# A change to a kernel

A Trainium2 kernel in raw Bass. Each change is traced through the code before it is run; then its result is given, and at the end why.

## The inputs

From the reference program:

~~~python
kernel_name = 'mk_adj_ffn_d1_adj_r2_f2d2fd'
~~~

The reference program's inputs, by name, type and shape:

~~~text
x: float32 [10000, 128]
adj: float32 [10000, 10000]
L0_gnn_item_feat: float32 [10000, 128]
L0_gnn_W_item: float32 [128, 128]
L0_gnn_b_item: float32 [128]
L0_gnn_W_user: float32 [128, 128]
L0_gnn_b_user: float32 [128]
L0_ffn_W_ih: float32 [512, 128]
L0_ffn_W_hh: float32 [512, 128]
L0_ffn_b_ih: float32 [512]
L0_ffn_b_hh: float32 [512]
L0_ffn_W_lin: float32 [2, 128]
L0_ffn_b_lin: float32 [2]
L0_ffn_fw_att: float32 [1, 128]
L0_ffn_bw_att: float32 [1, 128]
~~~

## The kernel

This version passes the check below. Parts that the changes do not touch are left out, as marked.

~~~python
from contextlib import ExitStack
import concourse.bass as bass
from concourse import mybir
P = 128
N = 10000
HID = 128
NB = 20
BW = N // NB
CH = N // P
TAIL = N - CH * P
PIECES = 20
SIZES = [CH // PIECES + (r < CH % PIECES) for r in range(PIECES)]
STARTS = [sum(SIZES[:r]) for r in range(PIECES)]
MAXC = max(SIZES)
RAW = 4
CUT = 4
HALF = 2
HALVES = 2 * PIECES
LAST = PIECES - 1
assert PIECES % RAW == 0 and HALVES % CUT == 0 and SIZES[LAST] < MAXC == 2 * HALF
SUB = 4
SW = BW // SUB
QUADS = (CH + 1 + 3) // 4
AHEAD = 3
PARTS = (0, 1, 4, 8, 12, 16, QUADS)
EPS = 1e-5
K = 250
L = N // K
W = L
STEPS = W + L
KG = K // 2
HL = L // 2
PAIRS = L // 2
SLOTS = K + 1
WHOLE = BW // L
assert BW - WHOLE * L == HL
OUTS = 25
OW = N // OUTS
HANDOVER_TOL = 2.0 ** -19
assert K * L == N and OW % L == 0 and L % 8 == 0 and OW >= 3 * L
Z_BANK = (0, 2)
T_BANK = (4, 5)
D_BANK = (6, 7)
AT = dict(relu=1, x1=2, bias=2, rows2=3, stats2=4, pair2=5, eps2=6, scale2=7, norm2=8, back2=9, out2=10,
          rows1=12, stats1=13, pair1=14, eps1=15, scale1=16, norm1=17, back1=18, out1=19,
          store=9, load=11, wx=10)
def program(nc, xT, itemT, adj_main, adj_tail, w_itemT, b_item, w_userT, b_user, w_ihT, w_hhT,
            b_ih, b_hh, w_linT, b_lin, fw, bw, out):
    f32 = mybir.dt.float32
    f32r = mybir.dt.float32r
    i32 = mybir.dt.int32
    ALU = mybir.AluOpType
    ACT = mybir.ActivationFunctionType
    ds = bass.ds
    x1_dram = nc.dram_tensor("x1_copy", (P, N), f32).ap()
    ctx = ExitStack()
    with ctx:
        def sb(name, shape, dt=f32, where=ctx):
            return where.enter_context(nc.sbuf_tensor(name, shape, dt))
        def pb(name, shape, where=ctx):
            return where.enter_context(nc.psum_tensor(name, shape, f32))
        def sem(name):
            return ctx.enter_context(nc.semaphore(name))
        u = sb("u", [P, L * SLOTS])
        centre = sb("centre", [P, P])
        ident = sb("ident", [P, P])
        ones = sb("ones", [P, P])
# ... lines 68 to 79 left out
        thr = sb("thr", [P, 1])
# ... lines 81 to 83 left out
        dfb = sb("dfb", [P, 1])
        mbw = sb("mbw", [P, 1])
        okmin = sb("okmin", [P, 1])
        flag = sb("flag", [P, 1], i32)
        total = sb("total", [P, 1])
        first = ExitStack()
# ... lines 90 to 115 left out
        x1 = sb("x1", [P, N])
        y = sb("y", [P, N])
        hist = sb("hist", [P, L, K])
        C = sb("C", [P, K])
# ... lines 120 to 125 left out
        gh = sb("gh", [P, 2, 2, K])
        mgh = sb("mgh", [P, 2, 2, K])
        run = sb("run", [P, 2, 2, K])
# ... lines 129 to 133 left out
        h_head = sb("h_head", [P, L])
        gh_head = sb("gh_head", [P, L])
        cum_head = sb("cum_head", [P, L + 1])
        y_head = sb("y_head", [P, L])
        cum = sb("cum", [P, K + 1])
        shift = sb("shift", [P, K])
        g_gt = sb("g_gt", [P, 4])
        g_fc = sb("g_fc", [P, 1])
        g_ig = sb("g_ig", [P, 1])
        g_tanh = sb("g_tanh", [P, 1])
        g_C = sb("g_C", [P, 1])
        g_H = sb("g_H", [P, 1])
        g_gh = sb("g_gh", [P, BW])
        g_cum = sb("g_cum", [P, BW + 1])
        psZ = pb("psZ", [P, 8, 512])
# ... lines 149 to 162 left out
        dfb_ready = sem("dfb_ready")
# ... lines 164 to 186 left out
        t0_ready = [sem("t0_a"), sem("t0_b")]
        t1_ready = [sem("t1_a"), sem("t1_b")]
# ... lines 189 to 197 left out
        head_steps = sem("head_steps")
        d_ready = sem("d_ready")
        gated = sem("gated")
        run_ready = sem("run_ready")
        run_reset = sem("run_reset")
        mgh_ready = sem("mgh_ready")
        run_c_ready = sem("run_c_ready")
        base_ready = sem("base_ready")
        own_ready = sem("own_ready")
        y_ready = sem("y_ready")
        check = sem("check")
        ok_sum = sem("ok_sum")
        flag_ready = sem("flag_ready")
        cum_ready = sem("cum_ready")
# ... lines 212 to 221 left out
        g_end = sem("g_end")
        g_restored = sem("g_restored")
        total_ready = sem("total_ready")
        shift_ready = sem("shift_ready")
        out_ready_v = sem("out_ready_v")
        out_ready_p = sem("out_ready_p")
        head_out = sem("head_out")
        out_done = sem("out_done")
        def cols(c0, n=1):
            return slice(c0 * BW, (c0 + n) * BW)
        def half_cols(r, h):
            n = HALF if h == 0 else SIZES[r] - HALF + (r == LAST)
            return n * BW, h * HALF * BW
        def by_pool(f):
            return f % 3 == 2
        def chunks_of(t, a, b):
            return t[:, a * L:b * L].rearrange("p (k l) -> p k l", l=L)
        def shift_of(a, b):
            return shift[:, a:b].unsqueeze(2).to_broadcast([P, b - a, L])
        def by_step(l0, l1, s0, s1):
            return u[:, :].rearrange("p (l s) -> p l s", s=SLOTS)[:, l0:l1, s0:s1]
        def zb(g, bank):
            return psZ[:, Z_BANK[g] + bank, 0:2 * KG]
        def tb(g, j, n=1):
            return psZ[:, T_BANK[g], j * KG:(j + n) * KG]
        def group(t, g):
            return t[:, g * KG:(g + 1) * KG]
        block = ctx.enter_context(nc.Block())
        @block.sync
        def _(sp):
            def load_items(i):
                c0, c1 = 4 * PARTS[i] * P, min(4 * PARTS[i + 1] * P, N)
                sp.dma_start(u[:, L + c0:L + c1], itemT[:, c0:c1]).then_inc(item_in[i], 16)
            load_items(0)
            load_items(1)
            def load_block(j, wait=True, move=True, prefetch=True, items={}):
                for r in range(PIECES):
                    if wait or r >= RAW:
                        sp.wait_ge(lo_ready, HALVES * j + 2 * (r - RAW + 1))
                    sp.dma_start(raw[:, r % RAW, 0:SIZES[r] * BW],
                                 adj_main[j, :, STARTS[r] * BW:(STARTS[r] + SIZES[r]) * BW])\
                        .then_inc(raw_in[r % RAW], 16)
                    if r == LAST:
                        sp.dma_start(raw[0:TAIL, r % RAW, SIZES[r] * BW:(SIZES[r] + 1) * BW], adj_tail[j])\
                            .then_inc(raw_in[r % RAW], 16)
                    for i in items.get(r, ()):
                        load_items(i)
                    if move and r == AT["store"]:
                        sp.wait_ge(x1_ready, j)
                        sp.dma_start(x1_dram[:, ds((j - 1) * BW, BW)], xb[:, (j + 1) % 2, :])\
                            .then_inc(x1_stored, 16)
                    if move and prefetch and r == AT["load"]:
                        sp.wait_ge(x1_stored, 16 * j)
                        sp.wait_ge(ln_rows, 2 * j + 1)
                        sp.dma_start(xb[:, (j + 1) % 2, :], xT[:, ds((j + 1) * BW, BW)]).then_inc(xb_in, 16)
            load_block(0, wait=False, move=False, items={0: (2,), 2: (3,), 3: (4, 5)})
            with nc.sync.Fori(1, NB - 1) as j:
                load_block(j)
            load_block(NB - 1, prefetch=False)
            sp.wait_ge(x1_ready, NB)
            sp.wait_ge(x1_stored, 16 * (NB - 1))
            sp.dma_start(x1_dram[:, cols(NB - 1)], xb[:, (NB - 1) % 2, :]).then_inc(x1_stored, 16)
            sp.wait_ge(x1_stored, 16 * NB)
            sp.wait_ge(u_ready, NB)
            sp.dma_start(x1[:, :], x1_dram).then_inc(x1_back, 16)
            by_v = by_p = 0
            for f in range(OUTS):
                if f == 0:
                    sp.wait_ge(head_out, 4)
                if by_pool(f):
                    by_p += 1
                    sp.wait_ge(out_ready_p, by_p)
                else:
                    by_v += 1
                    sp.wait_ge(out_ready_v, by_v)
                sp.dma_start(out[:, f * OW:(f + 1) * OW], y[:, f * OW:(f + 1) * OW]).then_inc(out_done, 16)
            sp.wait_ge(out_done, 16 * OUTS)
        @block.gpsimd
        def _(pool):
            pool.memset(ident[:, :], 0.0).then_inc(const_ready, 1)
            pool.memset(centre[:, :], -1.0 / HID).then_inc(const_ready, 1)
            pool.memset(ones[:, :], 1.0).then_inc(const_ready, 1)
            pool.memset(minus_half[:, :], -0.5).then_inc(const_ready, 1)
            pool.memset(inv_rows[:, :], 1.0 / HID).then_inc(const_ready, 1)
# ... lines 306 to 310 left out
            def inv_std(m):
                pool.wait_ge(ln_eps, m + 1)
                pool.tensor_tensor(rstd[:, :], var[:, :], minus_half[0:SW, :].to_broadcast([SW, SUB]),
                                   ALU.pow).then_inc(ln_rstd, 1)
# ... lines 315 to 336 left out
            def steps_of(t, i):
                return t[:, ds(2 * i, 2), :]
            def write_y(i, par):
                pool.wait_ge(run_c_ready, i + 1)
                pool.wait_ge(own_ready, i + 1)
                rows = y[:, :].rearrange("p (k l) -> p l k", l=L)[:, ds(2 * i, 2), :]
                pool.tensor_tensor(rows, own[:, par, :, :], run_c[:, par, :, :], ALU.add).then_inc(y_ready, 1)
            def sums(i, par, reset=False):
                pool.wait_ge(gated, i + 1)
                if reset:
                    pool.memset(run[:, par, 0, 0:3:2], 0.0).then_inc(run_reset, 1)
                    pool.wait_ge(run_reset, 1)
                pool.tensor_tensor(run[:, par, 1, :], run[:, par, 0, :], gh[:, par, 0, :], ALU.add)\
                    .then_inc(run_ready, 1)
                pool.wait_ge(run_ready, 2 * i + 2)
                if not (isinstance(i, int) and i == 0):
                    pool.wait_ge(run_c_ready, i)
                pool.tensor_tensor(run[:, 1 - par, 0, :], run[:, par, 1, :], gh[:, par, 1, :], ALU.add)\
                    .then_inc(run_ready, 1)
                if not (isinstance(i, int) and i == 0):
                    write_y(i - 1, 1 - par)
                rows = x1[:, :].rearrange("p (k l) -> p l k", l=L)[:, ds(2 * i, 2), :]
                pool.tensor_tensor(base[:, :, :], hist[:, ds(2 * i, 2), :], rows, ALU.add).then_inc(base_ready, 1)
                pool.wait_ge(base_ready, i + 1)
                pool.wait_ge(mgh_ready, i + 1)
                pool.tensor_tensor(own[:, par, :, :], base[:, :, :], mgh[:, par, :, :], ALU.add).then_inc(own_ready, 1)
                pool.wait_ge(own_ready, i + 1)
                pool.wait_ge(run_ready, 2 * i + 3)
            sums(0, 0)
            sums(1, 1)
            with nc.gpsimd.Fori(1, PAIRS // 4) as i:
                sums(2 * i, 0)
                sums(2 * i + 1, 1)
            pool.wait_ge(h_ready[0], W + HL)
            pool.tensor_copy(cap_h[:, 1:2], hist[:, HL - 1, 0:1]).then_inc(cap_h_ready, 1)
            pool.tensor_copy(cap_h[:, 0:1], hist[:, HL - 1, 2:3]).then_inc(cap_h_ready, 1)
            sums(PAIRS // 2, 0, reset=True)
            sums(PAIRS // 2 + 1, 1)
            with nc.gpsimd.Fori(PAIRS // 4 + 1, PAIRS // 2) as i:
                sums(2 * i, 0)
                sums(2 * i + 1, 1)
            write_y(PAIRS - 1, 1)
            pool.wait_ge(y_ready, PAIRS)
            pool.wait_ge(shift_ready, 1)
            for f in range(1, OUTS):
                if by_pool(f):
                    a, b = f * OW // L, (f + 1) * OW // L
                    pool.tensor_tensor(chunks_of(y, a, b), chunks_of(y, a, b), shift_of(a, b), ALU.add)\
                        .then_inc(out_ready_p, 1)
        @block.scalar
        def _(act):
            act.dma_start(wi[:, :], w_itemT).then_inc(wi_in, 16)
            act.dma_start(bi[:, :], b_item[0:1, :].to_broadcast([P, HID])).then_inc(wi_in, 16)
            act.dma_start(xb[:, 0, :], xT[:, cols(0)]).then_inc(x_in[0], 16)
            act.dma_start(wx[:, :], w_ihT).then_inc(wx_in, 16)
# ... lines 392 to 396 left out
            act.dma_start(wl[:, :], w_linT).then_inc(w_in, 16)
            act.dma_start(bl[:, :], b_lin[0:1, :].to_broadcast([P, 2])).then_inc(w_in, 16)
            act.dma_start(fwc[:, :], fw).then_inc(w_in, 16)
            act.dma_start(bwc[:, :], bw).then_inc(w_in, 16)
            act.dma_start(xb[:, 1, :], xT[:, cols(1)]).then_inc(x_in[1], 16)
            def relu(j):
                act.wait_ge(halves_done, HALVES * (j + 1))
                nc.scalar.activation(rl[:, :], psG[:, j % 2, 0:BW], ACT.Relu, bias=bu[:, 0:1])\
                    .then_inc(relu_done, 1)
            def normalise(m):
                act.wait_ge(ln_scale, m + 1)
                for s in range(SUB):
                    last = nc.scalar.activation(normed[0:SW, s * HID:(s + 1) * HID], psT[0:SW, s * HID:(s + 1) * HID],
                                                ACT.Identity, bias=shift_rows[:, s:s + 1], scale=rstd[:, s:s + 1])
                last.then_inc(ln_normed, 1)
            def out_v(m):
                act.wait_ge(ln_back, m + 1)
                nc.scalar.activation(v[:, :], psV[:, 0:BW], ACT.Copy).then_inc(v_ready, 1)
            def out_u(m, odd, pair):
                act.wait_ge(ln_back, m + 1)
                a, b = (HL, BW) if odd else (0, WHOLE * L)
                first = 1 + WHOLE + odd if odd else 1
                steps = u[:, :].rearrange("p (l s) -> p s l", s=SLOTS)
                nc.scalar.activation(steps[:, ds(first + 2 * BW // L * pair, WHOLE), :],
                                     psV[:, a:b].rearrange("p (s l) -> p s l", l=L), ACT.Copy, bias=1.0)
                half, a = (slice(HL, L), 0) if odd else (slice(0, HL), WHOLE * L)
                nc.scalar.activation(steps[:, ds(1 + WHOLE + 2 * BW // L * pair, 1), half],
                                     psV[:, a:a + HL].unsqueeze(1), ACT.Copy, bias=1.0).then_inc(u_ready, 1)
            def split_hi(j, r, h, wait=True):
                s = 2 * r + h
                n, at = half_cols(r, h)
                per_block = PIECES // RAW + (r % RAW == LAST % RAW)
                arrived = 16 * (per_block * j + r // RAW + 1 + (r == LAST))
                if h == 0:
                    act.wait_ge(raw_in[r % RAW], arrived)
                if wait or s >= CUT:
                    act.wait_ge(halves_done, HALVES * j + (s - CUT + 1))
                nc.scalar.activation(a_hi[:, s % CUT, 0:n], raw[:, r % RAW, at:at + n], ACT.Copy)\
                    .then_inc(hi_ready, 1)
# ... lines 436 to 453 left out
            def item_hi_part(q):
                act.wait_ge(item_sum, q + 1)
                n = min(4, CH + 1 - 4 * q) * HID
                src = u[:, L + 4 * q * P:L + 4 * q * P + n] if q < QUADS - 1 else sq[:, 0:n]
                nc.scalar.activation(item_hi[:, 4 * q * HID:4 * q * HID + n], src, ACT.Copy)\
                    .then_inc(item_hi_ready, 1)
# ... lines 460 to 469 left out
            def gates(n, g):
                act.wait_ge(z0_ready[g], n + 1)
                nc.scalar.activation(tb(g, 0, 2), zb(g, 0), ACT.Tanh).then_inc(t0_ready[g], 1)
                act.wait_ge(z1_ready[g], n + 1)
                nc.scalar.activation(go[:, g, :], zb(g, 1), ACT.Tanh).then_inc(t1_ready[g], 1)
            def cell_tanh(n, g):
                act.wait_ge(c_ready[g], n + 1)
                nc.scalar.activation(tb(g, 3), group(C, g), ACT.Tanh, scale=0.5).then_inc(th_ready[g], 1)
            def scale_gated(i, par):
                act.wait_ge(gated, i + 1)
                if not (isinstance(i, int) and i < 2):
                    act.wait_ge(own_ready, i - 1)
                nc.scalar.activation(mgh[:, par, :, :], gh[:, par, :, :], ACT.Copy, scale=mbw[:, 0:1])\
                    .then_inc(mgh_ready, 1)
            def scale_run(i, par):
                act.wait_ge(run_ready, 2 * i + 2)
                if not (isinstance(i, int) and i < 2):
                    act.wait_ge(y_ready, i - 1)
                nc.scalar.activation(run_c[:, par, :, :], run[:, par, :, :], ACT.Copy, scale=dfb[:, 0:1])\
                    .then_inc(run_c_ready, 1)
            def lstm(n, extra=None):
                gates(n, 0)
                gates(n, 1)
                cell_tanh(n, 0)
                if extra is not None:
                    extra()
                cell_tanh(n, 1)
            def lstm_pair(i, par):
                lstm(W + 2 * i + 3, lambda: scale_gated(i, par))
                lstm(W + 2 * i + 4, lambda: scale_run(i, par))
            act.wait_ge(u_ready, NB)
            act.wait_ge(dfb_ready, 1)
            with nc.scalar.Fori(0, W // 4) as i:
                for r in range(4):
# ... lines 504 to 507 left out
            lstm_pair(1, 1)
            with nc.scalar.Fori(1, PAIRS // 2 - 1) as i:
                lstm_pair(2 * i, 0)
                lstm_pair(2 * i + 1, 1)
            lstm(STEPS - 1, lambda: scale_gated(PAIRS - 2, 0))
            scale_run(PAIRS - 2, 0)
            scale_gated(PAIRS - 1, 1)
            scale_run(PAIRS - 1, 1)
            act.wait_ge(flag_ready, 1)
            redo = act.value_load(flag[0:1, 0:1], min_val=0, max_val=1)
            with act.If(redo > 0):
                with nc.scalar.Fori(0, N) as t:
                    act.wait_ge(g_z, t + 1)
                    nc.scalar.activation(g_gt[:, :], psZ[:, 0, 0:4], ACT.Tanh).then_inc(g_t, 1)
                    act.wait_ge(g_c, t + 1)
                    nc.scalar.activation(g_tanh[:, :], g_C[:, :], ACT.Tanh, scale=0.5).then_inc(g_th, 1)
        @block.tensor
        def _(pe):
            def to_rows(m, par):
                if not (isinstance(m, int) and m == 0):
                    pe.wait_ge(ln_normed, m)
                for s in range(SUB):
                    last = pe.transpose(psT[0:SW, s * HID:(s + 1) * HID], xb[:, par, s * SW:(s + 1) * SW], ident[:, :])
                last.then_inc(ln_rows, 1)
            def to_columns(m, reader=None, count=0):
                pe.wait_ge(ln_normed, m + 1)
                if reader is not None:
                    pe.wait_ge(reader, count)
                for s in range(SUB):
                    last = pe.transpose(psV[:, s * SW:(s + 1) * SW], normed[0:SW, s * HID:(s + 1) * HID],
                                        ident[0:SW, 0:SW])
                last.then_inc(ln_back, 1)
            def body(j, par, has2=True, has1=True, items=False):
                bank = psG[:, par, 0:BW]
                for r in range(PIECES):
# ... lines 543 to 610 left out
            def from_input(n, g, row, late=0, wait=True, alone=False):
                cols_in = u[:, ds(row * SLOTS + late + g * KG, KG)]
                for bank in range(2):
                    if wait:
                        pe.wait_ge((t0_ready, t1_ready)[bank][g], n)
                    for j in range(2):
                        q = 2 * bank + j
                        last = pe.matmul(zb(g, bank)[:, j * KG:(j + 1) * KG], wx[:, q * HID:(q + 1) * HID], cols_in,
                                         start=(j == 0), stop=alone, skip_group_check=True)
                    if alone:
                        last.then_inc((z0_ready, z1_ready)[bank][g], 1)
            def from_state(n, g, row):
                pe.wait_ge(h_ready[g], n)
                for bank in range(2):
                    for j in range(2):
                        q = 2 * bank + j
                        last = pe.matmul(zb(g, bank)[:, j * KG:(j + 1) * KG], wh[:, q * HID:(q + 1) * HID],
                                         hist[:, row, g * KG:(g + 1) * KG], start=False, stop=True,
                                         skip_group_check=True)
                    last.then_inc((z0_ready, z1_ready)[bank][g], 1)
            def logits(row, par, half):
                pe.matmul(psZ[:, D_BANK[par], half * K:(half + 1) * K], wd[:, :], hist[:, row, :],
                          start=True, stop=True).then_inc(d_ready, 1)
            def lstm(n, row, next_row, late=0):
                from_state(n, 0, row)
                from_state(n, 1, row)
                for g in range(2):
                    from_input(n + 1, g, next_row, late)
            def lstm_pair(i, par, more=True):
                for half in range(2):
                    n = W + 2 * i + half + 1
                    from_state(n, 0, 2 * i + half)
                    from_state(n, 1, 2 * i + half)
                    if half == 0 and not (isinstance(i, int) and i < 2):
                        pe.wait_ge(gated, i - 1)
                    logits(2 * i + half, par, half)
                    if more or half == 0:
                        for g in range(2):
                            from_input(n + 1, g, 2 * i + half + 2, 1)
# ... lines 650 to 667 left out
            pe.wait_ge(head_h, 1)
            pe.matmul(psZ[:, D_BANK[1], 0:L], wd[:, :], h_head[:, :], start=True, stop=True).then_inc(head_d, 1)
            lstm_pair(0, 0)
            pe.wait_ge(head_steps, 1)
            lstm_pair(1, 1)
            with nc.tensor.Fori(1, PAIRS // 4 - 1) as i:
# ... lines 674 to 678 left out
                lstm_pair(2 * i + 1, 1)
            lstm_pair(PAIRS - 2, 0)
            from_state(STEPS - 1, 0, L - 2)
            from_state(STEPS - 1, 1, L - 2)
            pe.wait_ge(gated, PAIRS - 2)
            logits(L - 2, 1, 0)
            pe.wait_ge(h_ready[0], STEPS)
            pe.wait_ge(h_ready[1], STEPS)
            logits(L - 1, 1, 1)
            pe.wait_ge(check, 5)
            pe.wait_ge(t0_ready[0], STEPS)
            pe.matmul(psZ[:, 0, 0:1], ones[:, :], okmin[:, :], start=True, stop=True).then_inc(ok_sum, 1)
            pe.wait_ge(flag_ready, 1)
            redo = pe.value_load(flag[0:1, 0:1], min_val=0, max_val=1)
            with pe.If(redo > 0):
                pe.wait_ge(g_restored, 2)
                with nc.tensor.Fori(0, K) as k:
                    with nc.tensor.Fori(0, L) as l:
                        pe.wait_ge(g_h, k * L + l + 1)
                        for q in range(4):
                            pe.matmul(psZ[:, 0, q:q + 1], wx[:, q * HID:(q + 1) * HID],
                                      u[:, ds(l * SLOTS + k + 1, 1)], start=True, stop=False)
                            last = pe.matmul(psZ[:, 0, q:q + 1], wh[:, q * HID:(q + 1) * HID], g_H[:, :],
                                             start=False, stop=True)
                        last.then_inc(g_z, 1)
                pe.wait_ge(g_hist, N)
                with nc.tensor.Fori(0, NB) as f:
# ... lines 706 to 709 left out
        def _(dve):
            def stats(m):
                dve.wait_ge(ln_rows, m + 1)
                for s in range(SUB):
                    dve.bn_stats(moments[:, s, :], psT[0:SW, s * HID:(s + 1) * HID]).then_inc(ln_moments, 1)
            def pair_up(m):
                dve.wait_ge(ln_moments, SUB * (m + 1))
                dve.tensor_tensor(mean_gap[:, :], moments[:, :, 1], moments[:, :, 4], ALU.subtract).then_inc(ln_pair, 1)
                dve.tensor_tensor(spread[:, :], moments[:, :, 2], moments[:, :, 5], ALU.add).then_inc(ln_pair, 1)
                dve.tensor_tensor(mean_sum[:, :], moments[:, :, 1], moments[:, :, 4], ALU.add).then_inc(ln_pair, 1)
            def eps(m):
                dve.wait_ge(ln_pair, 3 * (m + 1))
                dve.tensor_tensor(gap_sq[:, :], mean_gap[:, :], mean_gap[:, :], ALU.mult).then_inc(ln_terms, 1)
                dve.tensor_scalar(spread[:, :], spread[:, :], 1.0 / HID, EPS, ALU.mult, ALU.add).then_inc(ln_terms, 1)
                dve.wait_ge(ln_terms, 2 * (m + 1))
                dve.scalar_tensor_tensor(var[:, :], gap_sq[:, :], 0.25, spread[:, :], ALU.mult, ALU.add)\
                    .then_inc(ln_eps, 1)
            def row_scale(m):
                dve.wait_ge(ln_rstd, m + 1)
                dve.scalar_tensor_tensor(shift_rows[:, :], mean_sum[:, :], -0.5, rstd[:, :], ALU.mult, ALU.mult)\
                    .then_inc(ln_scale, 1)
            def add_relu(j):
                dve.wait_ge(relu_done, j + 1)
                dve.tensor_tensor(xb[:, j % 2, :], xb[:, j % 2, :], rl[:, :], ALU.add).then_inc(x1_ready, 1)
            def split_lo(j, r, h):
                s = 2 * r + h
                n, at = half_cols(r, h)
                dve.wait_ge(hi_ready, HALVES * j + s + 1)
                dve.tensor_tensor(a_lo[:, s % CUT, 0:n], raw[:, r % RAW, at:at + n],
                                  a_hi[:, s % CUT, 0:n].bitcast(f32), ALU.subtract).then_inc(lo_ready, 1)
# ... lines 740 to 757 left out
            def item_lo_part(q):
                n = min(4, CH + 1 - 4 * q)
                src = u[:, L + 4 * q * P:L + (4 * q + n) * P] if q < QUADS - 1 else sq[:, 0:n * HID]
                dve.wait_ge(item_hi_ready, q + 1)
                dve.tensor_tensor(item_lo[:, 4 * q * HID:(4 * q + n) * HID], src,
                                  item_hi[:, 4 * q * HID:(4 * q + n) * HID].bitcast(f32), ALU.subtract)\
                    .then_inc(item_ready, 1)
# ... lines 765 to 800 left out
            dve.wait_ge(wx_psum, 1)
            dve.tensor_scalar(wx[:, 0:2 * HID], psW[:, 0:2 * HID], 0.5, None, ALU.mult).then_inc(prep, 1)
            dve.tensor_scalar(wx[:, 2 * HID:3 * HID], psW[:, 2 * HID:3 * HID], 1.0, None, ALU.mult).then_inc(prep, 1)
            dve.tensor_scalar(wx[:, 3 * HID:4 * HID], psW[:, 3 * HID:4 * HID], 0.5, None, ALU.mult).then_inc(prep, 1)
            dve.wait_ge(w_in, 16 * 7)
            dve.tensor_scalar(wh[:, 0:2 * HID], wh[:, 0:2 * HID], 0.25, None, ALU.mult).then_inc(prep, 1)
            dve.tensor_scalar(wh[:, 2 * HID:3 * HID], wh[:, 2 * HID:3 * HID], 0.5, None, ALU.mult).then_inc(prep, 1)
            dve.tensor_scalar(wh[:, 3 * HID:4 * HID], wh[:, 3 * HID:4 * HID], 0.25, None, ALU.mult).then_inc(prep, 1)
            dve.tensor_tensor(wdc[:, :], wl[:, 1:2], wl[:, 0:1], ALU.subtract).then_inc(prep, 1)
            dve.tensor_tensor(thr0[:, :], bl[:, 0:1], bl[:, 1:2], ALU.subtract).then_inc(prep, 1)
            dve.tensor_scalar(hfw[:, :], fwc[:, :], 0.5, None, ALU.mult).then_inc(prep, 1)
            dve.tensor_scalar(mbw[:, :], bwc[:, :], -0.5, None, ALU.mult).then_inc(prep, 1)
            with nc.vector.Fori(1, NB - 1) as j:
                body(j)
# ... lines 815 to 818 left out
            eps(2 * NB - 1)
            row_scale(2 * NB - 1)
            dve.wait_ge(u_ready, NB)
            dve.memset(C[:, :], 0.0).then_inc(zeroed, 1)
            dve.wait_ge(prep, 12)
            dve.tensor_tensor(dfb[:, :], hfw[:, :], mbw[:, :], ALU.add).then_inc(dfb_ready, 1)
            dve.tensor_scalar(thr[:, :], thr0[:, :], 2.0, None, ALU.mult).then_inc(wd_ready, 1)
            dve.tensor_scalar(wd[:, :], ones[:, :], wdc[:, 0:1], None, ALU.mult).then_inc(wd_ready, 1)
            dve.wait_ge(zeroed, 1)
            def products(n, g):
                dve.wait_ge(t0_ready[g], n + 1)
                dve.scalar_tensor_tensor(tb(g, 2), tb(g, 1), 1.0, group(C, g), ALU.add, ALU.mult)\
                    .then_inc(parts[g], 1)
                dve.wait_ge(t1_ready[g], n + 1)
                dve.scalar_tensor_tensor(ig[:, g, :], tb(g, 0), 1.0, go[:, g, 0:KG], ALU.add, ALU.mult)\
                    .then_inc(parts[g], 1)
            def cell(n, g):
                dve.wait_ge(parts[g], 2 * n + 2)
                dve.scalar_tensor_tensor(group(C, g), tb(g, 2), 0.5, ig[:, g, :], ALU.mult, ALU.add)\
                    .then_inc(c_ready[g], 1)
            def state(n, g, row):
                dve.wait_ge(th_ready[g], n + 1)
                dve.scalar_tensor_tensor(hist[:, row, g * KG:(g + 1) * KG], go[:, g, KG:2 * KG], 1.0, tb(g, 3),
                                         ALU.add, ALU.mult).then_inc(h_ready[g], 1)
            def lstm(n, row):
                products(n, 0)
                cell(n, 0)
                products(n, 1)
                state(n, 0, row)
                cell(n, 1)
                state(n, 1, row)
            def gate(i, par):
                dve.wait_ge(d_ready, 2 * i + 2)
                if not (isinstance(i, int) and i < 2):
                    dve.wait_ge(run_ready, 2 * i - 1)
                    dve.wait_ge(mgh_ready, i - 1)
                d = psZ[:, D_BANK[par], 0:2 * K].rearrange("p (s k) -> p s k", k=K)
                dve.scalar_tensor_tensor(gh[:, par, :, :], d, thr[:, 0:1], hist[:, ds(2 * i, 2), :],
                                         ALU.is_gt, ALU.mult).then_inc(gated, 1)
            def lstm_pair(i, par):
                lstm(W + 2 * i + 2, 2 * i + 2)
                gate(i, par)
                lstm(W + 2 * i + 3, 2 * i + 3)
# ... lines 862 to 879 left out
            dve.tensor_tensor_scan(cum_head[:, 1:L + 1], gh_head[:, :], gh_head[:, :], cum_head[:, 0:1],
                                   ALU.add, ALU.bypass).then_inc(head_steps, 1)
            dve.scalar_tensor_tensor(y_head[:, :], gh_head[:, :], mbw[:, 0:1], h_head[:, :], ALU.mult, ALU.add)\
                .then_inc(head_steps, 1)
            lstm_pair(1, 1)
            dve.wait_ge(head_steps, 3)
            dve.scalar_tensor_tensor(y_head[:, :], cum_head[:, 0:L], dfb[:, 0:1], y_head[:, :], ALU.mult, ALU.add)\
                .then_inc(head_steps, 1)
            dve.tensor_copy(cum[:, 1:2], cum_head[:, L:L + 1]).then_inc(cum_ready, 1)
            dve.wait_ge(head_steps, 4)
            dve.tensor_tensor(y_head[:, :], y_head[:, :], x1_head[:, :], ALU.add).then_inc(head_steps, 1)
            with nc.vector.Fori(1, PAIRS // 4 - 1) as i:
                lstm_pair(2 * i, 0)
                lstm_pair(2 * i + 1, 1)
            lstm_pair(PAIRS // 2 - 2, 0)
            dve.wait_ge(c_ready[0], W + HL)
            dve.tensor_copy(cap_c[:, 1:2], C[:, 0:1]).then_inc(cap_ready, 1)
            dve.tensor_copy(cap_c[:, 0:1], C[:, 2:3]).then_inc(cap_ready, 1)
            lstm_pair(PAIRS // 2 - 1, 1)
            with nc.vector.Fori(PAIRS // 4, PAIRS // 2 - 1) as i:
                lstm_pair(2 * i, 0)
                lstm_pair(2 * i + 1, 1)
            dve.wait_ge(cap_h_ready, 3)
            lstm_pair(PAIRS - 2, 0)
            gate(PAIRS - 1, 1)
            dve.wait_ge(c_ready[0], STEPS)
            dve.wait_ge(c_ready[1], STEPS)
            dve.wait_ge(h_ready[0], STEPS)
            dve.wait_ge(h_ready[1], STEPS)
            dve.wait_ge(cap_ready, 3)
            dve.tensor_tensor(dif[:, 0:K - 1], hist[:, L - 1, 0:K - 1], cap_h[:, :], ALU.subtract).then_inc(check, 1)
            dve.tensor_tensor(dif[:, K - 1:], C[:, 0:K - 1], cap_c[:, :], ALU.subtract).then_inc(check, 1)
            dve.wait_ge(check, 2)
            dve.tensor_tensor(dif[:, :], dif[:, :], dif[:, :], ALU.mult).then_inc(check, 1)
            dve.wait_ge(check, 3)
            dve.tensor_scalar(dif[:, :], dif[:, :], HANDOVER_TOL ** 2, None, ALU.is_le).then_inc(check, 1)
            dve.wait_ge(check, 4)
            dve.tensor_reduce(okmin[:, :], dif[:, :], mybir.AxisListType.X, ALU.min).then_inc(check, 1)
            dve.wait_ge(run_ready, 2 * PAIRS + 1)
            dve.wait_ge(cum_ready, 1)
            dve.tensor_tensor(cum[:, 0:1], run[:, 0, 0, 1:2], cum[:, 1:2], ALU.add).then_inc(cum_ready, 1)
            dve.wait_ge(cum_ready, 2)
            dve.tensor_tensor(cum[:, 2:3], run[:, 0, 0, 0:1], cum[:, 0:1], ALU.add).then_inc(cum_ready, 1)
            dve.wait_ge(cum_ready, 3)
            dve.tensor_tensor_scan(cum[:, 3:K + 1], run[:, 0, 0, 2:K], run[:, 0, 0, 2:K], cum[:, 2:3],
                                   ALU.add, ALU.bypass).then_inc(cum_ready, 1)
            dve.wait_ge(cum_ready, 4)
            dve.wait_ge(ok_sum, 1)
            dve.tensor_scalar(flag[:, :], psZ[:, 0, 0:1], float(P) - 0.5, None, ALU.is_lt).then_inc(flag_ready, 1)
            dve.wait_ge(flag_ready, 1)
            redo = dve.value_load(flag[0:1, 0:1], min_val=0, max_val=1)
            with dve.If(redo > 0):
                dve.wait_ge(y_ready, PAIRS)
                dve.wait_ge(head_steps, 5)
                dve.tensor_copy(by_step(0, L, 1, 2), u_head[:, :]).then_inc(g_restored, 1)
                dve.tensor_copy(x1[:, 0:L], x1_head[:, :]).then_inc(g_restored, 1)
                dve.memset(g_C[:, :], 0.0).then_inc(g_restored, 1)
                dve.wait_ge(g_restored, 3)
                dve.memset(g_H[:, :], 0.0).then_inc(g_h, 1)
                with nc.vector.Fori(0, N) as t:
# ... lines 940 to 950 left out
                    dve.wait_ge(g_h, t + 2)
                    dve.tensor_copy(y[:, ds(t, 1)], g_H[:, :]).then_inc(g_hist, 1)
                dve.wait_ge(g_hist, N)
                dve.memset(g_cum[:, BW:BW + 1], 0.0).then_inc(g_out, 1)
                with nc.vector.Fori(0, NB) as f:
                    rows = y[:, ds(f * BW, BW)]
                    dve.wait_ge(g_out, 4 * f + 1)
                    dve.tensor_copy(g_cum[:, 0:1], g_cum[:, BW:BW + 1]).then_inc(g_out, 1)
                    dve.wait_ge(g_d, f + 1)
                    dve.scalar_tensor_tensor(g_gh[:, :], psZ[:, 2, 0:BW], thr[:, 0:1], rows, ALU.is_gt, ALU.mult)\
                        .then_inc(g_out, 1)
                    dve.wait_ge(g_out, 4 * f + 3)
                    dve.tensor_tensor_scan(g_cum[:, 1:BW + 1], g_gh[:, :], g_gh[:, :], g_cum[:, 0:1],
                                           ALU.add, ALU.bypass).then_inc(g_out, 1)
                    dve.scalar_tensor_tensor(rows, g_gh[:, :], mbw[:, 0:1], rows, ALU.mult, ALU.add)\
                        .then_inc(g_terms, 1)
                    dve.wait_ge(g_out, 4 * f + 4)
                    dve.wait_ge(g_terms, 2 * f + 1)
                    dve.scalar_tensor_tensor(rows, g_cum[:, 0:BW], dfb[:, 0:1], rows, ALU.mult, ALU.add)\
                        .then_inc(g_terms, 1)
                    dve.wait_ge(g_terms, 2 * f + 2)
                    dve.tensor_tensor(rows, rows, x1[:, ds(f * BW, BW)], ALU.add).then_inc(g_out, 1)
                dve.wait_ge(g_out, 4 * NB + 1)
                dve.memset(cum[:, 0:K], 0.0).then_inc(g_end, 1)
                dve.tensor_copy(cum[:, K:K + 1], g_cum[:, BW:BW + 1]).then_inc(g_end, 1)
                dve.tensor_copy(y_head[:, :], y[:, 0:L]).then_inc(g_end, 1)
                dve.wait_ge(g_end, 3)
                dve.tensor_copy(y[:, HL:L], y[:, 2 * L:2 * L + HL]).then_inc(g_end, 1)
                dve.wait_ge(g_end, 4)
            dve.scalar_tensor_tensor(total[:, :], cum[:, K:K + 1], -1.0, mbw[:, :], ALU.mult, ALU.mult)\
                .then_inc(total_ready, 1)
            dve.wait_ge(total_ready, 1)
            dve.tensor_scalar(shift[:, :], cum[:, 0:K], dfb[:, 0:1], total[:, 0:1], ALU.mult, ALU.add)\
                .then_inc(shift_ready, 1)
            dve.wait_ge(shift_ready, 1)
            dve.wait_ge(y_ready, PAIRS)
            dve.wait_ge(head_steps, 5)
            dve.tensor_scalar(y[:, 2 * L:2 * L + HL], y[:, HL:L], shift[:, 0:1], None, ALU.add).then_inc(head_out, 1)
            dve.tensor_scalar(y[:, 2 * L + HL:3 * L], y[:, 2 * L + HL:3 * L], shift[:, 2:3], None, ALU.add)\
                .then_inc(head_out, 1)
            dve.tensor_scalar(y[:, L:2 * L], y[:, L:2 * L], shift[:, 1:2], None, ALU.add).then_inc(head_out, 1)
            dve.wait_ge(head_out, 1)
            dve.tensor_scalar(y[:, 0:L], y_head[:, :], total[:, 0:1], None, ALU.add).then_inc(head_out, 1)
            for f in range(OUTS):
                if not by_pool(f):
                    a, b = max(f * OW // L, 3), (f + 1) * OW // L
                    dve.tensor_tensor(chunks_of(y, a, b), chunks_of(y, a, b), shift_of(a, b), ALU.add)\
                        .then_inc(out_ready_v, 1)
def kernel(x, adj, L0_gnn_item_feat, L0_gnn_W_item, L0_gnn_b_item, L0_gnn_W_user, L0_gnn_b_user,
           L0_ffn_W_ih, L0_ffn_W_hh, L0_ffn_b_ih, L0_ffn_b_hh, L0_ffn_W_lin, L0_ffn_b_lin,
           L0_ffn_fw_att, L0_ffn_bw_att):
    import numpy as np
    import concourse.bacc as bacc
    from concourse.bass_utils import run_bass_kernel_spmd
    adjT = np.asarray(adj).T
    main = adjT[:CH * P].reshape(CH, P, NB, BW).transpose(2, 1, 0, 3).reshape(NB, P, CH * BW)
    short = adjT[CH * P:].reshape(TAIL, NB, BW).transpose(1, 0, 2)
    host = [
        ("xT", np.asarray(x).T), ("itemT", np.asarray(L0_gnn_item_feat).T),
        ("adj_main", main), ("adj_tail", short),
        ("w_itemT", np.asarray(L0_gnn_W_item).T), ("b_item", np.asarray(L0_gnn_b_item).reshape(1, HID)),
        ("w_userT", np.asarray(L0_gnn_W_user).T), ("b_user", np.asarray(L0_gnn_b_user).reshape(HID, 1)),
        ("w_ihT", np.asarray(L0_ffn_W_ih).T), ("w_hhT", np.asarray(L0_ffn_W_hh).T),
        ("b_ih", np.asarray(L0_ffn_b_ih).reshape(1, 4 * HID)), ("b_hh", np.asarray(L0_ffn_b_hh).reshape(1, 4 * HID)),
        ("w_linT", np.asarray(L0_ffn_W_lin).T), ("b_lin", np.asarray(L0_ffn_b_lin).reshape(1, 2)),
        ("fw", np.asarray(L0_ffn_fw_att).reshape(HID, 1)), ("bw", np.asarray(L0_ffn_bw_att).reshape(HID, 1)),
    ]
    nc = bacc.Bacc("TRN2", target_bir_lowering=False, num_devices=1)
    arrays, args = {}, []
    for name, a in host:
        a = np.ascontiguousarray(a)
        arrays[f"in_{name}"] = a
        args.append(nc.dram_tensor(f"in_{name}", a.shape, mybir.dt.from_np(a.dtype), kind="ExternalInput").ap())
    out = nc.dram_tensor("out_0", (HID, N), mybir.dt.float32, kind="ExternalOutput").ap()
    program(nc, *args, out)
    r = run_bass_kernel_spmd(nc, [arrays], core_ids=[0])
    return np.ascontiguousarray(r.results[0]["out_0"].T)
~~~

## The check

Each version is built for the chip and then run in the instruction-level simulator with its race detector on. The run must end, and the outputs must be finite and agree with the reference within bounds. A version can fail by a data race, a semaphore race, a deadlock, NaN or inf, wrong values, a read of memory that it has not written, or a refusal by the build. The simulator fills memory that was never written with NaN and refuses most reads of bytes that still belong to an earlier tile. The race detector takes semaphore waits and drains, with what follows from them, as order. Queue order serves between TensorE's matmuls and transposes, except in the row-tile case below; on another engine it does not order a compute instruction's write after an earlier compute instruction's read, whatever the distance. It also counts as data races, when nothing orders them, two engines on one PSUM bank and 32-partition quadrant, reads included; two matmuls from different row tiles of one tiling mode into one bank and quadrant; and two Pool instructions in which different Q7 cores both read or both write the same 16 partitions, the cores being counted from each operand's start partition. A wait on an engine's compute instruction covers its earlier compute instructions. Most reads of SBUF or PSUM bytes last written under another tensor's name are refused, padding included.

## Change 1, to the kernel above

~~~diff
--- before.py
+++ after.py
@@ -41,6 +41,9 @@
 Z_BANK = (0, 2)
 T_BANK = (4, 5)
 D_BANK = (6, 7)
+SUM_BANK, TOT_BANK = (0, 3), 1
+SHIFT_BANK, OK_BANK = 4, 2
+CHECK_AFTER = 15
 AT = dict(relu=1, x1=2, bias=2, rows2=3, stats2=4, pair2=5, eps2=6, scale2=7, norm2=8, back2=9, out2=10,
           rows1=12, stats1=13, pair1=14, eps1=15, scale1=16, norm1=17, back1=18, out1=19,
           store=9, load=11, wx=10)
@@ -137,6 +140,7 @@
         y_head = sb("y_head", [P, L])
         cum = sb("cum", [P, K + 1])
         shift = sb("shift", [P, K])
+        dfd = sb("dfd", [P, P])
         g_gt = sb("g_gt", [P, 4])
         g_fc = sb("g_fc", [P, 1])
         g_ig = sb("g_ig", [P, 1])
@@ -226,6 +230,13 @@
         out_ready_v = sem("out_ready_v")
         out_ready_p = sem("out_ready_p")
         head_out = sem("head_out")
+        dfd_ready = sem("dfd_ready")
+        row_sums = sem("row_sums")
+        totals = sem("totals")
+        last_rows = sem("last_rows")
+        shift_sb_ready = sem("shift_sb_ready")
+        g_final = sem("g_final")
+        g_out_done = sem("g_out_done")
         out_done = sem("out_done")
         def cols(c0, n=1):
             return slice(c0 * BW, (c0 + n) * BW)
@@ -236,8 +247,10 @@
             return f % 3 == 2
         def chunks_of(t, a, b):
             return t[:, a * L:b * L].rearrange("p (k l) -> p k l", l=L)
-        def shift_of(a, b):
-            return shift[:, a:b].unsqueeze(2).to_broadcast([P, b - a, L])
+        def last_row(t, l):
+            return t[:, :].rearrange("p (k l) -> p k l", l=L)[:, :, l]
+        def shift_of(a, b, t=None):
+            return (shift if t is None else t)[:, a:b].unsqueeze(2).to_broadcast([P, b - a, L])
         def by_step(l0, l1, s0, s1):
             return u[:, :].rearrange("p (l s) -> p l s", s=SLOTS)[:, l0:l1, s0:s1]
         def zb(g, bank):
@@ -285,7 +298,7 @@
             sp.wait_ge(u_ready, NB)
             sp.dma_start(x1[:, :], x1_dram).then_inc(x1_back, 16)
             by_v = by_p = 0
-            for f in range(OUTS):
+            for f in (*range(1, OUTS), 0):
                 if f == 0:
                     sp.wait_ge(head_out, 4)
                 if by_pool(f):
@@ -372,12 +385,15 @@
             pool.tensor_copy(cap_h[:, 0:1], hist[:, HL - 1, 2:3]).then_inc(cap_h_ready, 1)
             sums(PAIRS // 2, 0, reset=True)
             sums(PAIRS // 2 + 1, 1)
-            with nc.gpsimd.Fori(PAIRS // 4 + 1, PAIRS // 2) as i:
+            with nc.gpsimd.Fori(PAIRS // 4 + 1, PAIRS // 2 - 1) as i:
                 sums(2 * i, 0)
                 sums(2 * i + 1, 1)
-            write_y(PAIRS - 1, 1)
-            pool.wait_ge(y_ready, PAIRS)
-            pool.wait_ge(shift_ready, 1)
+            sums(PAIRS - 2, 0)
+            pool.wait_ge(run_c_ready, PAIRS - 1)
+            write_y(PAIRS - 2, 0)
+            pool.wait_ge(y_ready, PAIRS - 1)
+            pool.wait_ge(last_rows, 2)
+            pool.wait_ge(shift_sb_ready, 1)
             for f in range(1, OUTS):
                 if by_pool(f):
                     a, b = f * OW // L, (f + 1) * OW // L
@@ -511,8 +527,9 @@
                 lstm_pair(2 * i + 1, 1)
             lstm(STEPS - 1, lambda: scale_gated(PAIRS - 2, 0))
             scale_run(PAIRS - 2, 0)
-            scale_gated(PAIRS - 1, 1)
-            scale_run(PAIRS - 1, 1)
+            act.wait_ge(total_ready, 1)
+            nc.scalar.activation(shift[:, :], cum[:, 0:K], ACT.Identity, scale=dfb[:, 0:1], bias=total[:, 0:1])\
+                .then_inc(shift_sb_ready, 1)
             act.wait_ge(flag_ready, 1)
             redo = act.value_load(flag[0:1, 0:1], min_val=0, max_val=1)
             with act.If(redo > 0):
@@ -521,6 +538,10 @@
                     nc.scalar.activation(g_gt[:, :], psZ[:, 0, 0:4], ACT.Tanh).then_inc(g_t, 1)
                     act.wait_ge(g_c, t + 1)
                     nc.scalar.activation(g_tanh[:, :], g_C[:, :], ACT.Tanh, scale=0.5).then_inc(g_th, 1)
+                with nc.scalar.Fori(0, OUTS) as f:
+                    act.wait_ge(g_final, f + 1)
+                    act.dma_start(out[:, ds(f * OW, OW)], y[:, ds(f * OW, OW)]).then_inc(g_out_done, 16)
+                act.wait_ge(g_out_done, 16 * OUTS)
         @block.tensor
         def _(pe):
             def to_rows(m, par):
@@ -682,12 +703,33 @@
             from_state(STEPS - 1, 1, L - 2)
             pe.wait_ge(gated, PAIRS - 2)
             logits(L - 2, 1, 0)
+            def add_up(w, columns, at, first=False, last=False):
+                return pe.matmul(psZ[:, SUM_BANK[at], 0:K], w[:, :], columns, start=first, stop=last,
+                                 skip_group_check=True)
+            def add_total(columns, first=False, last=False):
+                return pe.matmul(psZ[:, TOT_BANK, 0:K], ident[:, :], columns, start=first, stop=last)
+            pe.wait_ge(t1_ready[0], STEPS)
+            pe.wait_ge(t1_ready[1], STEPS)
+            pe.wait_ge(run_ready, 2 * PAIRS - 1)
+            add_up(ident, hist[:, L - 2, :], 0, first=True)
+            add_total(run[:, 1, 0, :], first=True)
             pe.wait_ge(h_ready[0], STEPS)
             pe.wait_ge(h_ready[1], STEPS)
-            logits(L - 1, 1, 1)
+            pe.wait_ge(gated, PAIRS - 1)
+            logits(L - 1, 0, 0)
+            pe.wait_ge(gated, PAIRS)
+            add_total(gh[:, 1, 0, :])
+            pe.wait_ge(dfd_ready, 1)
+            add_up(dfd, run[:, 1, 0, :], 0)
+            add_up(ident, last_row(x1, L - 2), 0, last=True).then_inc(row_sums, 1)
+            pe.wait_ge(gated, PAIRS + 1)
+            add_total(gh[:, 1, 1, :], last=True).then_inc(totals, 1)
+            add_up(ident, hist[:, L - 1, :], 1, first=True)
+            add_up(dfd, run[:, 1, 0, :], 1)
+            add_up(dfd, gh[:, 1, 0, :], 1)
+            add_up(ident, last_row(x1, L - 1), 1, last=True).then_inc(row_sums, 1)
             pe.wait_ge(check, 5)
-            pe.wait_ge(t0_ready[0], STEPS)
-            pe.matmul(psZ[:, 0, 0:1], ones[:, :], okmin[:, :], start=True, stop=True).then_inc(ok_sum, 1)
+            pe.matmul(psZ[:, OK_BANK, 0:1], ones[:, :], okmin[:, :], start=True, stop=True).then_inc(ok_sum, 1)
             pe.wait_ge(flag_ready, 1)
             redo = pe.value_load(flag[0:1, 0:1], min_val=0, max_val=1)
             with pe.If(redo > 0):
@@ -822,6 +864,8 @@
             dve.memset(C[:, :], 0.0).then_inc(zeroed, 1)
             dve.wait_ge(prep, 12)
             dve.tensor_tensor(dfb[:, :], hfw[:, :], mbw[:, :], ALU.add).then_inc(dfb_ready, 1)
+            dve.wait_ge(dfb_ready, 1)
+            dve.tensor_scalar(dfd[:, :], ident[:, :], dfb[:, 0:1], None, ALU.mult).then_inc(dfd_ready, 1)
             dve.tensor_scalar(thr[:, :], thr0[:, :], 2.0, None, ALU.mult).then_inc(wd_ready, 1)
             dve.tensor_scalar(wd[:, :], ones[:, :], wdc[:, 0:1], None, ALU.mult).then_inc(wd_ready, 1)
             dve.wait_ge(zeroed, 1)
@@ -901,7 +945,48 @@
                 lstm_pair(2 * i + 1, 1)
             dve.wait_ge(cap_h_ready, 3)
             lstm_pair(PAIRS - 2, 0)
-            gate(PAIRS - 1, 1)
+            def gate_row(half):
+                dve.scalar_tensor_tensor(gh[:, 1, half, :], psZ[:, D_BANK[1 - half], 0:K], thr[:, 0:1],
+                                         hist[:, L - 2 + half, :], ALU.is_gt, ALU.mult).then_inc(gated, 1)
+            def last_y(half):
+                dve.wait_ge(row_sums, half + 1)
+                dve.scalar_tensor_tensor(last_row(y, L - 2 + half), gh[:, 1, half, :], mbw[:, 0:1],
+                                         psZ[:, SUM_BANK[half], 0:K], ALU.mult, ALU.add)\
+                    .then_inc(last_rows, 1)
+            dve.wait_ge(d_ready, L - 1)
+            dve.wait_ge(run_ready, 2 * PAIRS - 3)
+            dve.wait_ge(mgh_ready, PAIRS - 2)
+            gate_row(0)
+            dve.wait_ge(d_ready, L)
+            gate_row(1)
+            last_y(0)
+            tot = psZ[:, TOT_BANK, :]
+            dve.wait_ge(totals, 1)
+            dve.wait_ge(cum_ready, 1)
+            dve.tensor_tensor(cum[:, 0:1], tot[:, 1:2], cum[:, 1:2], ALU.add).then_inc(cum_ready, 1)
+            dve.wait_ge(cum_ready, 2)
+            dve.tensor_tensor(cum[:, 2:3], tot[:, 0:1], cum[:, 0:1], ALU.add).then_inc(cum_ready, 1)
+            dve.wait_ge(cum_ready, 3)
+            dve.tensor_tensor_scan(cum[:, 3:K + 1], tot[:, 2:K], hist[:, 0, 2:K], cum[:, 2:3], ALU.add, ALU.bypass)\
+                .then_inc(cum_ready, 1)
+            last_y(1)
+            dve.wait_ge(cum_ready, 4)
+            dve.scalar_tensor_tensor(total[:, :], cum[:, K:K + 1], -1.0, mbw[:, :], ALU.mult, ALU.mult)\
+                .then_inc(total_ready, 1)
+            dve.wait_ge(total_ready, 1)
+            shift_ps = psZ[:, SHIFT_BANK, 0:K]
+            dve.tensor_scalar(shift_ps, cum[:, 0:K], dfb[:, 0:1], total[:, 0:1], ALU.mult, ALU.add)\
+                .then_inc(shift_ready, 1)
+            dve.wait_ge(shift_ready, 1)
+            dve.wait_ge(y_ready, PAIRS - 1)
+            dve.wait_ge(last_rows, 2)
+            def add_shift(f):
+                a, b = max(f * OW // L, 3), (f + 1) * OW // L
+                dve.tensor_tensor(chunks_of(y, a, b), chunks_of(y, a, b), shift_of(a, b, shift_ps), ALU.add)\
+                    .then_inc(out_ready_v, 1)
+            for f in range(1, CHECK_AFTER):
+                if not by_pool(f):
+                    add_shift(f)
             dve.wait_ge(c_ready[0], STEPS)
             dve.wait_ge(c_ready[1], STEPS)
             dve.wait_ge(h_ready[0], STEPS)
@@ -915,22 +1000,23 @@
             dve.tensor_scalar(dif[:, :], dif[:, :], HANDOVER_TOL ** 2, None, ALU.is_le).then_inc(check, 1)
             dve.wait_ge(check, 4)
             dve.tensor_reduce(okmin[:, :], dif[:, :], mybir.AxisListType.X, ALU.min).then_inc(check, 1)
-            dve.wait_ge(run_ready, 2 * PAIRS + 1)
-            dve.wait_ge(cum_ready, 1)
-            dve.tensor_tensor(cum[:, 0:1], run[:, 0, 0, 1:2], cum[:, 1:2], ALU.add).then_inc(cum_ready, 1)
-            dve.wait_ge(cum_ready, 2)
-            dve.tensor_tensor(cum[:, 2:3], run[:, 0, 0, 0:1], cum[:, 0:1], ALU.add).then_inc(cum_ready, 1)
-            dve.wait_ge(cum_ready, 3)
-            dve.tensor_tensor_scan(cum[:, 3:K + 1], run[:, 0, 0, 2:K], run[:, 0, 0, 2:K], cum[:, 2:3],
-                                   ALU.add, ALU.bypass).then_inc(cum_ready, 1)
-            dve.wait_ge(cum_ready, 4)
+            for f in range(CHECK_AFTER, OUTS):
+                if not by_pool(f):
+                    add_shift(f)
+            dve.wait_ge(head_steps, 5)
+            dve.tensor_scalar(y[:, 2 * L:2 * L + HL], y[:, HL:L], shift_ps[:, 0:1], None, ALU.add).then_inc(head_out, 1)
+            dve.tensor_scalar(y[:, 2 * L + HL:3 * L], y[:, 2 * L + HL:3 * L], shift_ps[:, 2:3], None, ALU.add)\
+                .then_inc(head_out, 1)
+            dve.tensor_scalar(y[:, L:2 * L], y[:, L:2 * L], shift_ps[:, 1:2], None, ALU.add).then_inc(head_out, 1)
+            dve.wait_ge(head_out, 1)
+            dve.tensor_scalar(y[:, 0:L], y_head[:, :], total[:, 0:1], None, ALU.add).then_inc(head_out, 1)
+            add_shift(0)
             dve.wait_ge(ok_sum, 1)
-            dve.tensor_scalar(flag[:, :], psZ[:, 0, 0:1], float(P) - 0.5, None, ALU.is_lt).then_inc(flag_ready, 1)
+            dve.tensor_scalar(flag[:, :], psZ[:, OK_BANK, 0:1], float(P) - 0.5, None, ALU.is_lt).then_inc(flag_ready, 1)
             dve.wait_ge(flag_ready, 1)
             redo = dve.value_load(flag[0:1, 0:1], min_val=0, max_val=1)
             with dve.If(redo > 0):
-                dve.wait_ge(y_ready, PAIRS)
-                dve.wait_ge(head_steps, 5)
+                dve.wait_ge(out_done, 16 * OUTS)
                 dve.tensor_copy(by_step(0, L, 1, 2), u_head[:, :]).then_inc(g_restored, 1)
                 dve.tensor_copy(x1[:, 0:L], x1_head[:, :]).then_inc(g_restored, 1)
                 dve.memset(g_C[:, :], 0.0).then_inc(g_restored, 1)
@@ -971,31 +1057,12 @@
                     dve.wait_ge(g_terms, 2 * f + 2)
                     dve.tensor_tensor(rows, rows, x1[:, ds(f * BW, BW)], ALU.add).then_inc(g_out, 1)
                 dve.wait_ge(g_out, 4 * NB + 1)
-                dve.memset(cum[:, 0:K], 0.0).then_inc(g_end, 1)
-                dve.tensor_copy(cum[:, K:K + 1], g_cum[:, BW:BW + 1]).then_inc(g_end, 1)
-                dve.tensor_copy(y_head[:, :], y[:, 0:L]).then_inc(g_end, 1)
-                dve.wait_ge(g_end, 3)
-                dve.tensor_copy(y[:, HL:L], y[:, 2 * L:2 * L + HL]).then_inc(g_end, 1)
-                dve.wait_ge(g_end, 4)
-            dve.scalar_tensor_tensor(total[:, :], cum[:, K:K + 1], -1.0, mbw[:, :], ALU.mult, ALU.mult)\
-                .then_inc(total_ready, 1)
-            dve.wait_ge(total_ready, 1)
-            dve.tensor_scalar(shift[:, :], cum[:, 0:K], dfb[:, 0:1], total[:, 0:1], ALU.mult, ALU.add)\
-                .then_inc(shift_ready, 1)
-            dve.wait_ge(shift_ready, 1)
-            dve.wait_ge(y_ready, PAIRS)
-            dve.wait_ge(head_steps, 5)
-            dve.tensor_scalar(y[:, 2 * L:2 * L + HL], y[:, HL:L], shift[:, 0:1], None, ALU.add).then_inc(head_out, 1)
-            dve.tensor_scalar(y[:, 2 * L + HL:3 * L], y[:, 2 * L + HL:3 * L], shift[:, 2:3], None, ALU.add)\
-                .then_inc(head_out, 1)
-            dve.tensor_scalar(y[:, L:2 * L], y[:, L:2 * L], shift[:, 1:2], None, ALU.add).then_inc(head_out, 1)
-            dve.wait_ge(head_out, 1)
-            dve.tensor_scalar(y[:, 0:L], y_head[:, :], total[:, 0:1], None, ALU.add).then_inc(head_out, 1)
-            for f in range(OUTS):
-                if not by_pool(f):
-                    a, b = max(f * OW // L, 3), (f + 1) * OW // L
-                    dve.tensor_tensor(chunks_of(y, a, b), chunks_of(y, a, b), shift_of(a, b), ALU.add)\
-                        .then_inc(out_ready_v, 1)
+                dve.scalar_tensor_tensor(total[:, :], g_cum[:, BW:BW + 1], -1.0, mbw[:, :], ALU.mult, ALU.mult)\
+                    .then_inc(g_end, 1)
+                dve.wait_ge(g_end, 1)
+                with nc.vector.Fori(0, OUTS) as f:
+                    rows = y[:, ds(f * OW, OW)]
+                    dve.tensor_scalar(rows, rows, total[:, 0:1], None, ALU.add).then_inc(g_final, 1)
 def kernel(x, adj, L0_gnn_item_feat, L0_gnn_W_item, L0_gnn_b_item, L0_gnn_W_user, L0_gnn_b_user,
            L0_ffn_W_ih, L0_ffn_W_hh, L0_ffn_b_ih, L0_ffn_b_hh, L0_ffn_W_lin, L0_ffn_b_lin,
            L0_ffn_fw_att, L0_ffn_bw_att):
~~~

### Trace

1. The hunks in order.
 - Constants: SUM_BANK (0, 3), TOT_BANK 1, SHIFT_BANK 4, OK_BANK 2, CHECK_AFTER 15.
 - `dfd` [P, P]: 512 bytes per partition. Seven semaphores. `last_row`, and a `shift_of` that takes a source.
 - SP: output tiles go 1..24, then 0.
 - Pool: the sums end at PAIRS-2, then `write_y(PAIRS - 2, 0)`; waits on last_rows and shift_sb_ready.
 - ACT: the last scale_gated/scale_run go, SBUF `shift` is computed here; the guard path stores `out`.
 - PE: sums in banks 0, 1, 3; the logits of row L-1 go to D_BANK[0]; ok_sum to bank 2.
 - DVE: dfd; gate_row, last_y, cum from PSUM, shift_ps, the adds before the check; a new guard ending.

2. Numbers: L = 40, K = 250, PAIRS = 20, STEPS = 80. `zb` gives group 0 banks 0 and 1, group 1 banks 2 and 3; `tb` gives 4 and 5; logits 6 and 7.

3. Pool trips. The first loop does pairs 2..9, then 10 and 11; `Fori(6, 9)` does 12..17; then `sums(18, 0)`. run_ready stands at 2i+3 after pair i (initial 1 included, as `wait_ge(run_ready, 2 * i + 2)` after one increment shows), so 39 at the end. Its second add writes `run[:, 1, 0, :]`. `write_y(17, 1)` is inside; the added one waits run_c_ready 19 and own_ready 19. ACT's `scale_run(18, 0)` gives 19. y_ready ends at 19 = PAIRS - 1, as both new waits ask. The printed waits for PAIRS are gone. No count is out of reach.

4. Are banks 0..3 free when PE starts the sums? `pe.wait_ge(t1_ready[0], STEPS)` and the same for group 1 follow ACT's last reads of banks 1 and 3; ACT's reads of banks 0 and 2 are earlier instructions, which the wait covers. The old t0_ready wait is thereby replaced. Closed for ok_sum in bank 2 as well.

5. Accumulation. Bank 0 is opened by `add_up(ident, hist[:, L - 2, :], 0, first=True)`, bank 1 by `add_total(..., first=True)`, bank 3 later. The Trainium skill says a first matmul clears the bits of its own 2 KiB bank only, so three open groups in three banks do not disturb each other. Every group writes the same columns 0:250 in each matmul.

6. Values. Row 38 was hist + x1 + mbw*gh0 + dfb*run0; bank 0 holds hist, dfb*run0 and x1, and last_y adds gh0*mbw. Row 39 needs dfb*(run0 + gh0): bank 3 gets both dfd products. `dfd` is diagonal, so the transposed stationary operand changes nothing. Bank 1 gets run0 + gh0 + gh1, the old final `run[:, 0, 0]`. These equal the removed results up to rounding.

7. Gate counts. `gate(18)` leaves gated at 19. PE's `logits(38, 1, 0)` takes bank 7 after gated 18, whose gate(17) read bank 7; d_ready becomes 39. `logits(39, 0, 0)` takes bank 6 after gated 19, past gate(18)'s read. `gate_row(0)` reads bank 7, `gate_row(1)` bank 6, matching `D_BANK[1 - half]`; PE in 6 beside DVE in 7 is no conflict. Overwriting `gh[:, 1]`: run_ready 37 is past Pool's pair 17, mgh_ready 18 past ACT's scale_gated(17).

8. Cycle? PE waits run_ready 39 before logits(39). That needs Pool at gated 19, which DVE gives before its last LSTM step, and run_c_ready 18 from ACT's pair 17. PE then waits gated 20, from gate_row(0), needing only d_ready 39. gate_row(1) needs d_ready 40, already issued. last_y(0) needs row_sums 1, which precedes PE's wait for gated 21, and gate_row(1) comes before last_y(0). The chain runs forward.

9. Reads of x1 and hist by PE. Pool reads all of x1's rows in sums, and PE's run_ready wait follows all of these reads but the last pair's; the load of x1 precedes Pool's reads through its own wait, whose line is left out with lines 315 to 336. Later printed writes to x1 lie only in the guard, behind out_done. hist row 39 follows both h_ready waits.

10. DVE's own dependencies. last_y reads gh that gate_row wrote: row_sums 1 comes after PE's gated 20, row_sums 2 after gated 21, so the data has landed. `cum` steps are separated by cum_ready 1, 2, 3, 4. The scan has tot in PSUM and `hist[:, 0, 2:K]` in SBUF: one PSUM tensor input, both 248 long; bypass ignores finite hist. total waits itself, then shift_ps does.

11. Does shift_ps, bank 4 columns 0:250, overwrite unfinished reads? Those columns are tb(0, 0) and tb(0, 1). ACT wrote them; DVE's products read them, and cell waits `parts[0]` 2n+2, which orders the reads. ACT's last bank 4 write is the tanh that state awaited by th_ready[0] 80. Bank 4 is afterwards DVE's alone. Pool gets the SBUF copy, so it does not touch PSUM. A pointer scalar in PSUM (`shift_ps[:, 0:1]`) beside an SBUF tensor is allowed: the Trainium skill says pointer scalars do not count toward the limit of one PSUM tensor.

12. y writers. DVE's last_y writes columns 40k+38 and 40k+39 while Pool's write_y(18) writes 40k+36 and 40k+37: interleaved, not overlapping. Both adders then wait for y_ready 19 and last_rows 2. Pool and DVE chunks are disjoint.

13. Output counts. DVE order is non-pool 1..14, 15..24, then 0; SP's order is the same, so its 17th out_ready_v is tile 0, with head_out 4 also awaited. `add_shift(0)` covers chunks 3..9. y_head has head_steps 5; overwriting `y[:, 0:L]` waits head_out 1.

14. ACT's shift reads cum and total after total_ready, which follows cum_ready 4. Pool's shift_sb_ready covers it. DVE's guard rewrite of total is behind out_done, which implies Pool's tiles and so ACT's read.

15. dfd: dfb_ready is awaited before the read, PE waits dfd_ready. Its bytes may overlie first-phase tensors; the allocation lines 90 to 115 are left out, and the write sits after DVE's u_ready NB wait. A store from xb still in flight there cannot be tested; no printed line shows such an overlap. The total SBUF space cannot be formed; growth is half a KiB.

16. Weighing: no failing chain appears. The riskiest access is the write of shift_ps into bank 4, closed by parts[0] and th_ready[0]; next is last_y beside Pool's write_y, closed by disjoint columns. The unseen placement of dfd leaves some doubt. The forecast is a pass.

Verdict before the run: it passes the check (chance of passing: 77 in 100).

### Result

The version passed the check. It also gave the right result on a Trainium2 chip.

## Why change 1 passed

A near version failed with a data race:

~~~text
PsumBankConflict: PSUM bank conflict (core 0): PE WRITE(psZ) and the earlier DVE READ(psZ) both use PSUM bank 7, partitions 0-31, and nothing orders them: the earlier instruction is DVE instruction #1987 and engine PE is only synchronized with DVE instructions through #1986.
[cut]
~~~

From that version to this one (the hunks that bear on the fault; 3 others are left out):

~~~diff
--- before.py
+++ after.py
@@ -716,16 +716,17 @@
             pe.wait_ge(h_ready[0], STEPS)
             pe.wait_ge(h_ready[1], STEPS)
-            logits(L - 1, 1, 1)
+            pe.wait_ge(gated, PAIRS - 1)
+            logits(L - 1, 0, 0)
             pe.wait_ge(gated, PAIRS)
             add_total(gh[:, 1, 0, :])
             pe.wait_ge(dfd_ready, 1)
             add_up(dfd, run[:, 1, 0, :], 0)
-            add_up(ident, last_row(L - 2), 0, last=True).then_inc(row_sums, 1)
+            add_up(ident, last_row(x1, L - 2), 0, last=True).then_inc(row_sums, 1)
             pe.wait_ge(gated, PAIRS + 1)
             add_total(gh[:, 1, 1, :], last=True).then_inc(totals, 1)
-            add_up(ident, hist[:, L - 1, :], 1)
+            add_up(ident, hist[:, L - 1, :], 1, first=True)
             add_up(dfd, run[:, 1, 0, :], 1)
             add_up(dfd, gh[:, 1, 0, :], 1)
-            add_up(ident, last_row(L - 1), 1, last=True).then_inc(row_sums, 1)
+            add_up(ident, last_row(x1, L - 1), 1, last=True).then_inc(row_sums, 1)
             pe.wait_ge(check, 5)
             pe.matmul(psZ[:, OK_BANK, 0:1], ones[:, :], okmin[:, :], start=True, stop=True).then_inc(ok_sum, 1)
@@ -946,10 +947,10 @@
             lstm_pair(PAIRS - 2, 0)
             def gate_row(half):
-                dve.scalar_tensor_tensor(gh[:, 1, half, :], psZ[:, D_BANK[1], half * K:(half + 1) * K], thr[:, 0:1],
+                dve.scalar_tensor_tensor(gh[:, 1, half, :], psZ[:, D_BANK[1 - half], 0:K], thr[:, 0:1],
                                          hist[:, L - 2 + half, :], ALU.is_gt, ALU.mult).then_inc(gated, 1)
             def last_y(half):
                 dve.wait_ge(row_sums, half + 1)
-                dve.scalar_tensor_tensor(last_row(L - 2 + half), gh[:, 1, half, :], mbw[:, 0:1],
-                                         psZ[:, SUM_BANK, half * K:(half + 1) * K], ALU.mult, ALU.add)\
+                dve.scalar_tensor_tensor(last_row(y, L - 2 + half), gh[:, 1, half, :], mbw[:, 0:1],
+                                         psZ[:, SUM_BANK[half], 0:K], ALU.mult, ALU.add)\
                     .then_inc(last_rows, 1)
             dve.wait_ge(d_ready, L - 1)
~~~

The easiest place to break was the logits of row 39. `gate_row(0)` now reads row 38's logits alone, so PE may be writing row 39's meanwhile. In the kernel before the change, `gate(PAIRS - 1, 1)` waited `d_ready` 40, so both logits were finished before DVE read bank 7.

This version writes row 39 with `logits(L - 1, 0, 0)` into bank 6, behind `pe.wait_ge(gated, PAIRS - 1)`: value 19, from gate(18), the last reader of bank 6. `D_BANK[1 - half]` sends `gate_row(0)` to bank 7 and `gate_row(1)` to bank 6.

The near version kept `logits(L - 1, 1, 1)` in bank 7 after only the two `h_ready` waits. The message names PE's write and DVE's read in bank 7, with PE synchronized through #1986. Likely #1986 is the last `state` and #1987 `gate_row(0)`, which fits the printed order. Disjoint columns do not help. The rule stands in the check and in the Trainium skill's page on PSUM: two engines may not use one bank and quadrant unordered.

The near version's two row sums shared one bank likewise, as its `psZ[:, SUM_BANK, half * K:(half + 1) * K]` shows: `last_y(0)` could read beside PE's second sum. `SUM_BANK[1]` is now 3. The message, as far as it is printed, does not name that pair.

The trace in hindsight. Step 7 decided it: it placed row 39's logits in bank 6 after gated 19, past gate(18)'s read, and set `gate_row(0)` on bank 7.

Step 5 is false in "three open groups in three banks": at most two are open. Bank 0 ends at its `last=True`, bank 1 at `totals`, and only then does bank 3 begin. The finding stands, since each bank clears its own bits.

Step 9 is false in "Pool reads all of x1's rows in sums": the sums now end at pair 18, so Pool reads rows 0 to 37 there, and rows 38 and 39 are read by PE. The order still holds if Pool waits for the load, because `sp.dma_start(x1[:, :], x1_dram)` brings all rows in one DMA. Step 8's "needing only d_ready 39" leaves out the waits for run_ready 37 and mgh_ready 18, which step 7 lists; both come earlier in the chain, so no cycle arises.

The other counts hold on recount: run_ready 39, y_ready 19, d_ready 40, 17 DVE tiles.

Steps 9 and 15 rested partly on left-out lines. The pass settles in the simulator the doubt about dfd's bytes; the correct chip result is one run. Step 16 ranked bank 4 above the bank 7 pair that a neighbouring version actually lost.

To carry over. When one joint read of a PSUM bank is split so that the reader starts after the first half, check that the producer's second half waits for that read or goes to another bank whose last reader it has awaited; disjoint columns are not enough.
